# A change to a kernel

A Trainium2 kernel in raw Bass. Each change is traced through the code before it is run; then its result is given, and at the end why.

## The inputs

From the reference program:

~~~python
kernel_name = 'mk_recurrent_d2_jaxref_r8_05c400'
~~~

The reference program's inputs, by name, type and shape:

~~~text
L0_attn_X: float32 [4, 1024, 128]
L0_attn_W_qkv: float32 [128, 3072]
L0_attn_W_out: float32 [1024, 128]
L0_ffn_router_w: float32 [8, 128]
L0_ffn_w_fc: float32 [8, 512, 128]
L0_ffn_w_proj: float32 [8, 128, 512]
L0_ffn_shared_fc: float32 [512, 128]
L0_ffn_shared_proj: float32 [128, 512]
L1_attn_dt: float32 [64]
L1_attn_A: float32 [64]
L1_attn_Bmat: float32 [128, 64]
L1_attn_C: float32 [64, 128]
L1_attn_D: float32 [128]
L1_attn_norm_w: float32 [128]
L1_ffn_w_gate: float32 [352, 128]
L1_ffn_w_up: float32 [352, 128]
L1_ffn_w_down: float32 [128, 352]
~~~

## The kernel

This version passes the check below. Parts that the changes do not touch are left out, as marked.

~~~python
import concourse.bass as bass
from concourse import mybir
from contextlib import ExitStack
F32 = mybir.dt.float32
F32R = mybir.dt.float32r
U32 = mybir.dt.uint32
ALU = mybir.AluOpType
ACT = mybir.ActivationFunctionType
AX = mybir.AxisListType
B, T, D = 4, 1024, 128
NT = B * T
P = 128
TILES = NT // P
TPB = T // P
CH = 512
NCH = NT // CH
H, DH = 16, 64
PAIRS = H // 2
# ... lines 19 to 25 stand in the diff
IB = [(0, 128), (128, 128), (256, 96)]
# ... lines 27 to 29 left out
def attention_early(nc, ctx, g):
    sb, pb, sem = g.scope(ctx)
    g.qkv = sb("qkv_raw", [P, PAIRS, 3, 2 * DH], F32)
    g.wout = sb("wout_raw", [P, PAIRS, D], F32)
    g.w_hi = sb("w_hi", [P, 2, 2 * DH], F32R)
    g.w_lo = sb("w_lo", [P, 2, 2 * DH], F32R)
    g.wv_hi = sb("wv_hi", [P, PAIRS, 2 * DH], F32R)
    g.wv_lo = sb("wv_lo", [P, PAIRS, 2 * DH], F32R)
    g.wo = [sb(f"wo{i}", [P, D], F32) for i in range(2)]
# ... lines 39 to 44 stand in the diff
    g.V = [sb(f"V{p}", [P, TPB, 2 * DH], F32) for p in range(2)]
    g.attn_w_in = sem("attn_w_in")
# ... lines 47 to 50 left out
def rest_of_w_qkv(nc, g, src):
    nc.gpsimd.tensor_tensor(g.w_lo[:, :, :].rearrange("p c d -> p (c d)"), src,
                            g.w_hi[:, :, :].rearrange("p c d -> p (c d)").bitcast(F32), ALU.subtract).then_inc(g.wlo_staged, 1)
def layer0_norm_and_router(nc, ctx, g):
    sb, pb, sem = g.scope(ctx)
    x_tok = g.x_tok[:, :].rearrange("p (n d) -> p n d", d=D)
# ... lines 57 to 74 left out
    before = sb("before", [P, P], F32)
    ones = sb("ln_ones", [P, P], F32)
# ... lines 77 to 83 stand in the diff
    fills = sb("fills", [P, E], F32)
    ends = sb("ends", [P, E], F32)
# ... lines 86 to 93 left out
    ps_lg = [pb(f"ps_lg{i}", [P, TPB * E]) for i in range(2)]
    ps_n = [pb(f"ps_n{i}", [P, TILES * E]) for i in range(2)]
    x_in = [sem(f"x_in{b}") for b in range(B)]
    consts_in = sem("consts_in")
    zeros_done = sem("zeros_done")
    zeroed = sem("zeroed")
    mh_done = sem("mh_done")
    stats_done = sem("stats_done")
    var_done = sem("var_done")
    rstd_done = sem("rstd_done")
    xn_done = sem("xn_done")
    xt_ready = sem("xt_ready")
    hi_done = sem("hi_done")
    lo_done = sem("lo_done")
# ... lines 108 to 117 left out
    def cols(b):
        return slice(b * T, (b + 1) * T)
    with nc.Block() as block:
        @block.sync
        def _(sp):
            for b in range(B):
                sp.dma_start(x_tok[:, tiles(b), :], g.inp["X"][b].rearrange("(n p) d -> p n d", p=P)).then_inc(x_in[b], 16)
                if b == 0:
                    for dst, src in ((g.ident, "ident_d"), (rw_raw, "router_wT"), (iota8, "iota8_d"), (before, "before_d"),
                                     (tile_no, "tile_no_d"), (row_no, "row_no_d")):
                        sp.dma_start(dst[:, :], g.inp[src]).then_inc(consts_in, 16)
                    sp.dma_start(carry[:, :, :], g.inp["carry_d"]).then_inc(consts_in, 16)
# ... lines 130 to 135 stand in the diff
                sp.dma_start(rows[k], zeros[:, :]).then_inc(zeroed, 16)
            sp.wait_ge(zeroed, 64)
        @block.gpsimd
        def _(pool):
            nc.gpsimd.memset(mhalf[:, :], -0.5).then_inc(mh_done, 1)
            pool.wait_ge(mh_done, 1)
            for b in range(B):
                pool.wait_ge(var_done, b + 1)
                nc.gpsimd.tensor_tensor(rstd[:, b, :], var_eps[:, b, :], mhalf[:, :], ALU.pow).then_inc(rstd_done, 1)
                if b == 0:
                    nc.gpsimd.memset(ones[:, :], 1.0).then_inc(mh_done, 1)
                    nc.gpsimd.memset(zeros[:, :], 0.0).then_inc(zeros_done, 1)
            pool.wait_ge(rstd_done, B)
            pool.wait_ge(mh_done, 2)
            pool.wait_ge(zeros_done, 1)
            nc.gpsimd.memset(g.ones_r[:, :].bitcast(F32), 1.0).then_inc(g.preset, 1)
            nc.gpsimd.memset(g.mxw[:, :, :], 0.0).then_inc(g.preset, 1)
            nc.gpsimd.memset(g.V[1][:, TPB - 2:TPB, :], 0.0).then_inc(g.preset, 1)
            nc.gpsimd.memset(g.probs[:, :, :, :], 0.0).then_inc(g.preset, 1)
# ... lines 155 to 157 left out
            pool.sem_inc(g.add_done, ADD0 - 1)
# ... lines 159 to 162 left out
        def _(act):
# ... lines 164 to 170 stand in the diff
            nc.scalar.activation(g.w_hi[:, :, :], g.qkv[:, 0, 0:2, :], ACT.Copy).then_inc(g.w_staged, 1)
            act.wait_ge(gap_done, B)
            nc.scalar.activation(ratio[:, :], gap[:, :], ACT.Exp).then_inc(ratio_done, 1)
        @block.vector
        def _(v):
# ... lines 176 to 198 left out
            def low(b):
                v.wait_ge(hi_done, b + 1)
                nc.vector.tensor_tensor(g.xl[:, cols(b)], ps_t[b % 2][:, :], g.xh[:, cols(b)].bitcast(F32), ALU.subtract).then_inc(lo_done, 1)
# ... lines 202 to 271 left out
        def _(pe):
# ... lines 273 to 300 left out
            pe.wait_ge(picks_done, B)
# ... lines 302 to 305 left out
def expert_tiles(nc, ctx, g, routed):
    sb, pb, sem = g.scope(ctx)
# ... lines 308 to 338 stand in the diff
    ps_o = [pb(f"{tag}ps_o{i}", [P, CH]) for i in range(NO)]
# ... lines 340 to 349 stand in the diff
    hi_done = sem(tag + "hi_done")
    lo_done = sem(tag + "lo_done")
    down_done = sem(tag + "down_done")
    o_done = sem(tag + "o_done")
    y_ready = sem(tag + "y_ready")
# ... lines 355 to 366 stand in the diff
        gate_done = sem("gate_done")
    def is_int(i, value):
        return isinstance(i, int) and i == value
# ... lines 370 to 378 stand in the diff
        return near(i, q, NB)
    def turns(eng, body):
        body(0)
        if LAST > 1:
# ... lines 383 to 402 stand in the diff
                pe.wait_ge(x_in[s], i * 16 + 16)
# ... lines 404 to 419 stand in the diff
                    xh, xl = x_hi[s % NX][:, :], x_lo[s % NX][:, :]
# ... lines 421 to 427 left out
                nc.tensor.matmul(z, wl[:, w], xh, start=False, stop=True).then_inc(z_ready, 1)
# ... lines 429 to 440 stand in the diff
                nc.tensor.matmul(o, wh[:, w], h_hi[:, q % NH, :], start=j == 0, stop=False)
                nc.tensor.matmul(o, wl[:, w], h_hi[:, q % NH, :], start=False, stop=False)
                nc.tensor.matmul(o, wh[:, w], h_lo[:, q % NH, :], start=False, stop=j == FT - 1).then_inc(down_done, 1)
            def token_rows(i, s):
                pe.wait_ge(o_done, NO + i * NS + s + 1)
                pe.wait_ge(y_done, i * NS + s + 1)
# ... lines 447 to 454 stand in the diff
                        tokens(*tile(i, s + 1))
                    if blk(i, q - LAG):
# ... lines 457 to 489 stand in the diff
            def relu(i, q):
                act.wait_ge(z_ready, i * NB + q + 1)
                act.wait_ge(sq_done, i * NB + q + 1)
                nc.scalar.activation(r[:, q % NZ, :], ps_z[q % NZ][:, :], ACT.Relu).then_inc(relu_done, 1)
            def high(i, q):
                act.wait_ge(sq_done, NZ + i * NB + q + 1)
                act.wait_ge(down_done, i * NB + q + 1)
                nc.scalar.activation(h_hi[:, q % NH, :], r2[:, q % NH, :], ACT.Copy).then_inc(hi_done, 1)
            def result(i, s):
                act.wait_ge(down_done, NH + (i * NS + s + 1) * FT)
                if routed:
                    act.wait_ge(y_ready, i * NS + s + 1)
                    dst = oT[s % NO][:, :]
# ... lines 503 to 650 stand in the diff
    KT = T // P
# ... lines 652 to 657 stand in the diff
    P0 = 2
    PRESETS = 6
    HEADS = [slice(x * DH, (x + 1) * DH) for x in range(2)]
    qkv, wout, w_hi, w_lo, wv_hi, wv_lo, wo = g.qkv, g.wout, g.w_hi, g.w_lo, g.wv_hi, g.wv_lo, g.wo
    probs, psum_k, mask, ones, ones_r, mxw, V = g.probs, g.psum_k, g.mask, g.ones, g.ones_r, g.mxw, g.V
    w_in, preset, w_staged, wlo_staged, add_done = g.attn_w_in, g.preset, g.w_staged, g.wlo_staged, g.add_done
# ... lines 664 to 670 left out
    raw = sb("attn_raw", [P, CH], F32)
# ... lines 672 to 678 stand in the diff
    ps_v = pb("ps_v", [P, CH])
    ps_x = pb("ps_x", [P, CH])
# ... lines 681 to 690 left out
    xa_done = sem("xa_done")
    xv_done = sem("xv_done")
    rden_done = sem("rden_done")
    picked = sem("picked")
# ... lines 695 to 700 stand in the diff
    LIST = [name for names in VISIT for name in names]
    FIRST = ["K0", "Q0", "K1", "V0", "V1", "Q1", "V2", "max0", "V3"]
    FIRST_MAX = {"Q0": range(0, 4), "K1": range(4, KT)}
    LAST = ["out0", "den1", "out1"]
# ... lines 705 to 737 left out
    with nc.Block() as block:
        @block.sync
# ... lines 740 to 745 stand in the diff
                n = i * 2
                sp.wait_ge(v_ready, n * 2 + 1)
                move(1)
# ... lines 749 to 756 stand in the diff
                names = FIRST if n is None else LAST if n is N else LIST
# ... lines 758 to 908 left out
        def _(act):
# ... lines 910 to 914 left out
            def read(n, name, par):
# ... lines 916 to 918 left out
                if name[0] in "KQ":
                    nc.scalar.activation((k_hi if name[0] == "K" else q_hi)[par][:, chunk(name)], ps_x[:, :], ACT.Copy).then_inc(hi_done, 1)
                elif name[0] == "V":
                    two = int(name[1]) + (0 if n is None else 2 - 2 * par)
                    rows = V_next[:, two * 2:two * 2 + 2, :].rearrange("p t d -> p (t d)")
                    if n is not None and two == 0:
                        act.wait_ge(v_moved[1], n // 2 * 16 + 16)
# ... lines 926 to 931 stand in the diff
            act.wait_ge(preset, PRESETS)
            nc.scalar.activation(warm[:, :], ones[:, 0:1], ACT.Exp)
            act.sem_inc(p_done, P0)
            for name in FIRST:
                read(None, name, 0)
                if name == "V2":
                    nc.scalar.activation(w_hi[:, :, :], qkv[:, 1, 0:2, :], ACT.Copy).then_inc(w_staged, 1)
            for n, par in pairs(act):
                for t in range(STEPS):
# ... lines 941 to 953 left out
                    if p == VISITS // 2:
                        act.wait_ge(attn_done, n * 2 + 2)
# ... lines 956 to 961 stand in the diff
            read(N, "den1", 0)
        @block.gpsimd
        def _(pool):
# ... lines 965 to 981 stand in the diff
# ... lines 982 to 995 left out
        def _(v):
# ... lines 997 to 1005 left out
            def low(n, name, par):
                hi, lo = (k_hi, k_lo) if name[0] == "K" else (q_hi, q_lo)
                v.wait_ge(hi_done, rounded(n, name))
                nc.vector.tensor_tensor(lo[par][:, chunk(name)], ps_x[:, :], hi[par][:, chunk(name)].bitcast(F32), ALU.subtract).then_inc(xv_done, 1)
            def shifts(n, name):
                hf = int(name[3])
                v.wait_ge(x_ready, nth(n, name))
                nc.vector.tensor_tensor(shift[hf][:, :].rearrange("p (j q) -> p j q", j=4),
                                        ps_x[:, 0:P].unsqueeze(1).to_broadcast([P, 4, P]),
                                        mask[:, :].unsqueeze(2).to_broadcast([P, 4, P]), ALU.mult).then_inc(shift_done, 1)
                v.wait_ge(shift_done, 1 if n is None else n * 2 + (2 if hf else 3))
                v.sem_inc(xv_done, 1)
            def inverse(n, hf, part):
                cols = slice(part * P, (part + 1) * P)
                v.wait_ge(xa_done, reads(n, f"den{hf}"))
# ... lines 1021 to 1026 stand in the diff
                v.wait_ge(raw_done, k)
                nc.vector.tensor_tensor(attn[:, :], raw[:, :], rden[:, :], ALU.mult).then_inc(attn_done, 1)
            def add_out(n, name):
                pair = (n + N - 1) % N
# ... lines 1031 to 1037 stand in the diff
                if name[0] in "KQ":
                    low(None, name, 0)
# ... lines 1040 to 1045 left out
            for n, par in pairs(v):
# ... lines 1047 to 1069 left out
                step(9)
# ... lines 1071 to 1076 stand in the diff
                step(13)
# ... lines 1078 to 1114 left out
def layer1(nc, ctx, g):
    sb, pb, sem = g.scope(ctx)
# ... lines 1117 to 1121 left out
    LAST = NCH - 1
# ... lines 1123 to 1172 left out
    ps_x = ps_a[:, 0:CH]
# ... lines 1174 to 1177 left out
    x_in = [sem(f"x1_in{b}") for b in range(B)]
    c_in = sem("l1_consts_in")
    w_in = sem("l1_weights_in")
# ... lines 1181 to 1194 left out
    y_ready = sem("y_ready")
    y_done = sem("y_done")
# ... lines 1197 to 1217 left out
    o_done = sem("o_done")
    stored = sem("stored")
    def rows(b):
        return slice(b * TPB, (b + 1) * TPB)
    def blocks(ap):
        return ap.rearrange("p (n k) -> p n k", k=BLK)
# ... lines 1224 to 1233 left out
    def first(c):
# ... lines 1235 to 1248 left out
    with nc.Block() as block:
# ... lines 1250 to 1266 left out
        def _(pool):
# ... lines 1268 to 1314 left out
            def body(c):
                n = streams_before(c)
                if not first(c):
                    pool.wait_ge(hT_ready, c)
                for i, end in enumerate((A_END, 2 * QS if no_input(c) else B_END)):
                    pool.wait_ge(q_step, steps_before(c) + end)
                    scaled(hq[:, i * HT:(i + 1) * HT, :].rearrange("p t (n k) -> p (t n) k", k=BLK), q_h[i],
                           n + i).then_inc(hq_done, 1)
                    if i == 0 and not last(c):
                        hidden(c + 1, 0)
                        hidden(c + 1, 1)
                if not no_input(c):
                    quantised_input(c + 3, steps_before(c) + X_END, n + 2)
            chunks(body)(pool)
        @block.scalar
        def _(act):
# ... lines 1331 to 1334 left out
            def weights():
                act.wait_ge(wT_ready, 1)
                for k in range(2):
                    nc.scalar.activation(wT_gu[:, k * INNER:(k + 1) * INNER], ps_c[:, k * CH:k * CH + INNER], ACT.Copy)
                for j, (lo, n) in enumerate(IB):
                    ins = nc.scalar.activation(wT_dn[0:n, j, :], ps_d[0:n, j * P:(j + 1) * P], ACT.Copy)
                ins.then_inc(wT_done, 1)
# ... lines 1342 to 1364 left out
            def gate(c):
                act.wait_ge(dn_ready, c + 1)
                if not first(c):
                    act.wait_ge(pr2_done, c)
                nc.scalar.activation(g1[:, :], ps_x, ACT.Silu).then_inc(g1_done, 1)
# ... lines 1370 to 1395 left out
            def body(c):
                if not first(c):
                    gate(c - 1)
                if not no_hidden(c):
                    input_T(c + 2)
                if first(c):
                    recurrence(0)
                if not no_result(c):
                    finish(c - 2)
                act.wait_ge(hT_ready, c + 1)
                for j, (lo, n) in enumerate(IB):
                    ins = nc.scalar.activation(hqT[0:n, j, :], ps_h[j][0:n, :], ACT.Copy)
                ins.then_inc(hT_done, 1)
                if not no_hidden(c):
                    gate_up(c + 2)
                if first(c):
                    recurrence(1)
# ... lines 1413 to 1417 left out
        def _(v):
# ... lines 1419 to 1436 left out
            def moments(b):
# ... lines 1438 to 1442 left out
                gate = g.gate[:, b * T:(b + 1) * T]
# ... lines 1444 to 1488 left out
            def body(c):
                hA, hB = ((h[:, bass.ds(c % 2, 1), i * HT:(i + 1) * HT, :].rearrange("p a t (n k) -> p (a t n) k", k=BLK),
                           *(a[:] for a in q_h[i])) for i in range(2))
                v.wait_ge(h_done, c * TC + HT)
                if not first(c):
                    v.wait_ge(hq_done, 2 * c - 1)
                quantise(nc, v, q_step, steps_before(c), [hA])
                if not no_result(c):
                    gated(c - 2)
                v.wait_ge(h_done, c * TC + TC)
                if not first(c):
                    v.wait_ge(hq_done, 2 * c)
                if no_input(c):
                    quantise(nc, v, q_step, steps_before(c) + QS, [hB])
                else:
                    v.wait_ge(xq_done, c + 3)
                    quantise(nc, v, q_step, steps_before(c) + QS, [hB, (input_rows(c + 3), *(a[:] for a in q_x))])
                if first(c):
                    states_of(1)
# ... lines 1508 to 1520 left out
        def _(pe):
# ... lines 1522 to 1528 left out
            def weights():
                pe.wait_ge(wq_done, 2)
                pe.wait_ge(ud_done, 1)
                for k in range(2):
                    for j, (lo, n) in enumerate(IB):
                        nc.tensor.transpose(ps_c[:, k * CH + lo:k * CH + lo + n], wq_gu[0:n, 3 * k + j, :], g.ident[0:n, 0:n])
                for j, (lo, n) in enumerate(IB):
                    ins = nc.tensor.transpose(ps_d[0:n, j * P:(j + 1) * P], wq_dn[:, lo:lo + n], g.ident[:, :])
                ins.then_inc(wT_ready, 1)
            def state_inputs(b):
# ... lines 1539 to 1550 left out
                for k in range(HALF):
                    cols = slice(k * CH, (k + 1) * CH)
# ... lines 1553 to 1567 left out
            def token_rows(c):
                pe.wait_ge(pr2_done, c + 1)
                for t in range(TC):
                    o = ps_o[:, t * P:(t + 1) * P]
                    nc.tensor.matmul(o, pr2[:, t * P:(t + 1) * P], g.ident[:, :], start=True, stop=False)
                    ins = nc.tensor.matmul(o, g.ident[:, :], x1[:, bass.ds(c * TC + t, 1), :].rearrange("p a d -> p (a d)"), start=False, stop=True)
                ins.then_inc(o_ready, 1)
# ... lines 1575 to 1597 left out
            def body(c):
# ... lines 1599 to 1633 left out
        def sb(name, shape, dt):
            return ctx.enter_context(nc.sbuf_tensor(name, shape, dt))
        def pb(name, shape):
            return ctx.enter_context(nc.psum_tensor(name, shape, F32))
        def sem(name):
            return ctx.enter_context(nc.semaphore(name))
        return sb, pb, sem
def program(nc, args, out):
# ... lines 1642 to 1649 stand in the diff
        g.x_tok = sb("x_tok", [P, NT], F32)
        g.gate = g.x_tok
# ... lines 1652 to 1671 left out
def layouts(np, a):
    c = np.ascontiguousarray
    def both(fc, proj):
        n = fc.shape[0]
        up = fc.transpose(0, 2, 1)
        dn = proj.transpose(0, 2, 1).reshape(n, FT, P, D).transpose(0, 2, 1, 3).reshape(n, P, FF)
        return c(np.concatenate([up, dn], axis=2).reshape(n * P, 2 * FF))
    wq = a["L0_attn_W_qkv"].reshape(D, PAIRS, 2 * DH, 3)
    carry = np.ones((P, E, TILES), np.float32)
    carry[:, :, 0] = 0.0
    mask = np.zeros((2, DH, 4), np.float32)
    for j in range(4):
        mask[:, j, j] = -1.0
    return {
# ... lines 1686 to 1694 left out
        "shared_d": both(a["L0_ffn_shared_fc"][None], a["L0_ffn_shared_proj"][None]),
# ... lines 1696 to 1701 stand in the diff
        "C_d": c(np.concatenate([a["L1_attn_C"]] * 2)),
# ... lines 1703 to 1721 left out
~~~

## The check

Each version is built for the chip and then run in the instruction-level simulator with its race detector on. The run must end, and the outputs must be finite and agree with the reference within bounds. A version can fail by a data race, a semaphore race, a deadlock, NaN or inf, wrong values, a read of memory that it has not written, or a refusal by the build. The simulator fills memory that was never written with NaN and refuses most reads of bytes that still belong to an earlier tile. The race detector takes semaphore waits and drains, with what follows from them, as order. Queue order serves between TensorE's matmuls and transposes, except in the row-tile case below; on another engine it does not order a compute instruction's write after an earlier compute instruction's read, whatever the distance. It also counts as data races, when nothing orders them, two engines on one PSUM bank and 32-partition quadrant, reads included; two matmuls from different row tiles of one tiling mode into one bank and quadrant; and two Pool instructions in which different Q7 cores both read or both write the same 16 partitions, the cores being counted from each operand's start partition. A wait on an engine's compute instruction covers its earlier compute instructions. Most reads of SBUF or PSUM bytes last written under another tensor's name are refused, padding included.

## Change 1, to the kernel above

~~~diff
--- before.py
+++ after.py
@@ -19,7 +19,8 @@
 RING = 8
 ADD0 = 8
 E, FF = 8, 512
-ROUTED = -(-(2 * NT // CH + E - 1) // 4) * 4
+ROUTED = 2 * NT // CH + E - 1
+ROW = D + 1
 FT = FF // P
 S = 64
 INNER = 352
@@ -39,6 +40,7 @@
     g.probs = sb("probs", [P, RING, 2, CH], F32)
     g.psum_k = [sb(f"psum_k{h}", [P, 2, CH], F32) for h in range(2)]
     g.mask = sb("mask", [P, 4], F32)
+    g.place = sb("place", [P, 2, TILES], U32)
     g.ones = sb("ones", [P, DH], F32)
     g.ones_r = sb("ones_r", [P, P], F32R)
     g.mxw = sb("mxw", [P, 2, DH], F32)
@@ -77,7 +79,7 @@
     carry = sb("carry", [P, E, TILES], F32)
     tile_no = sb("tile_no", [P, ROUTED], F32)
     row_no = sb("row_no", [P, 1], F32)
-    zeros = sb("zeros", [P, ROUTED * CH * D // P // 4], F32)
+    zeros = sb("zeros", [P, ROUTED * CH * ROW // P // 4], F32)
     in_tile = sb("in_tile", [P, E, TILES], F32)
     up_to = sb("up_to", [P, E, TILES], F32)
     count = sb("count", [P, E], U32)
@@ -130,6 +132,7 @@
             sp.dma_start(g.qkv[:, :, :, :], g.inp["qkv_d"]).then_inc(g.attn_w_in, 16)
             sp.dma_start(g.wout[:, :, :], g.inp["wout_d"]).then_inc(g.attn_w_in, 16)
             sp.dma_start(g.mask[:, :], g.inp["mask_d"]).then_inc(g.attn_w_in, 16)
+            sp.dma_start(g.place[:, :, :], g.inp["place_d"]).then_inc(g.attn_w_in, 16)
             sp.wait_ge(zeros_done, 1)
             rows = g.rows[:, :].rearrange("(k p n) d -> k p (n d)", k=4, p=P)
             for k in range(4):
@@ -164,7 +167,7 @@
             for b in range(B):
                 act.wait_ge(xt_ready, b + 1)
                 nc.scalar.activation(g.xh[:, cols(b)], ps_t[b % 2][:, :], ACT.Copy).then_inc(hi_done, 1)
-            act.wait_ge(g.attn_w_in, 48)
+            act.wait_ge(g.attn_w_in, 64)
             nc.scalar.activation(g.wo[0][:, :], g.wout[:, 0, :], ACT.Copy)
             nc.scalar.activation(g.wo[1][:, :], g.wout[:, 1, :], ACT.Copy)
             nc.scalar.activation(g.wv_hi[:, :, :], g.qkv[:, :, 2, :], ACT.Copy)
@@ -308,31 +311,37 @@
     tag = "r_" if routed else "s_"
     NTI = ROUTED if routed else NCH
     NS = 4
-    NI = NTI // NS
+    NI = -(-NTI // NS)
     NB = NS * FT
     LAST = NI - 1
+    NTL = NTI - LAST * NS
+    NBL = NTL * FT
     LAG = 5
     SPLIT = 2
     NZ = 4
     NH = 8
     NO = 2
-    NW = 2 if routed else 1
+    NW = NS if routed else 1
     NX = 2
     r = sb(tag + "relu", [P, NZ, CH], F32)
     r2 = sb(tag + "relu2", [P, NH, CH], F32)
     h_hi = sb(tag + "h_hi", [P, NH, CH], F32R)
     h_lo = sb(tag + "h_lo", [P, NH, CH], F32R)
-    w_raw = [sb(f"{tag}w_raw{s}", [P, 2 * FF], F32) for s in range(NS if routed else 1)]
-    w_hi = [sb(f"{tag}w_hi{s}", [P, 2 * FF], F32R) for s in range(NW)]
-    w_lo = [sb(f"{tag}w_lo{s}", [P, 2 * FF], F32R) for s in range(NW)]
     if routed:
+        w = [sb(f"{tag}w{s}", [P, 4 * FF], F32R) for s in range(NS)]
+        w_hi = [t[:, 0:2 * FF] for t in w]
+        w_lo = [t[:, 2 * FF:4 * FF] for t in w]
         w_row = [sb(f"{tag}w_row{s}", [P, 1], U32) for s in range(NS)]
-        x_raw = [sb(f"{tag}x_raw{s}", [P, CH // P, D], F32) for s in range(NS)]
+        x_raw = [sb(f"{tag}x_raw{s}", [P, CH // P, ROW], F32) for s in range(NS)]
         x_hi = [sb(f"{tag}x_hi{s}", [P, CH], F32R) for s in range(NX)]
         x_lo = [sb(f"{tag}x_lo{s}", [P, CH], F32R) for s in range(NX)]
         oT = [sb(f"{tag}oT{s}", [P, CH], F32) for s in range(NO)]
         y_row = [sb(f"{tag}y_row{s}", [P, CH // P, D], F32) for s in range(NS)]
+        y_at = [sb(f"{tag}y_at{s}", [P, CH // P, 1], U32) for s in range(NS)]
     else:
+        w_raw = sb("s_w_raw", [P, 2 * FF], F32)
+        w_hi = [sb("s_w_hi", [P, 2 * FF], F32R)]
+        w_lo = [sb("s_w_lo", [P, 2 * FF], F32R)]
         oT_all = sb("s_oT", [P, NT], F32)
         y = [sb(f"y{k}", [P, TILES, D], F32) for k in range(2)]
     ps_z = [pb(f"{tag}ps_z{i}", [P, CH]) for i in range(NZ)]
@@ -340,10 +349,6 @@
     ps_2 = pb(tag + "ps_2", [P, 2 * CH])
     ps_x, ps_y = ps_2[:, 0:CH], ps_2[:, CH:2 * CH]
     w_in = [sem(f"{tag}w_in{s}") for s in range(NS if routed else 1)]
-    uphi_done = sem(tag + "uphi_done")
-    dnhi_done = sem(tag + "dnhi_done")
-    uplo_done = sem(tag + "uplo_done")
-    dnlo_done = sem(tag + "dnlo_done")
     z_ready = sem(tag + "z_ready")
     relu_done = sem(tag + "relu_done")
     sq_done = sem(tag + "sq_done")
@@ -355,12 +360,18 @@
     if routed:
         x_in = [sem(f"x_in{s}") for s in range(NS)]
         row_done = sem("row_done")
+        at_done = sem("at_done")
+        places_begun = sem("places_begun")
+        store_begun = sem("store_begun")
+        weights_begun = sem("weights_begun")
         xt_ready = sem("xt_ready")
         xhi_done = sem("xhi_done")
         xlo_done = sem("xlo_done")
         y_done = sem("y_done")
         y_out = [sem(f"y_out{s}") for s in range(NS)]
     else:
+        whi_done = sem("s_whi_done")
+        wlo_done = sem("s_wlo_done")
         y_in = [[sem(f"y_in{b}{k}") for k in range(2)] for b in range(B)]
         sum_step = sem("sum_step")
         sum_done = sem("sum_done")
@@ -370,9 +381,11 @@
     def near(i, k, n):
         if k < 0:
             return None if is_int(i, 0) else (i - 1, k + n)
-        if k >= n:
-            return None if is_int(i, LAST) else (i + 1, k - n)
-        return i, k
+        if is_int(i, LAST):
+            return (i, k) if k < n * NTL // NS else None
+        return (i, k) if k < n else (i + 1, k - n)
+    def blocks(i):
+        return range(NBL if is_int(i, LAST) else NB)
     def tile(i, s):
         return near(i, s, NS)
     def blk(i, q):
@@ -383,20 +396,33 @@
             with eng.Fori(1, LAST) as i:
                 body(i)
         body(LAST)
+    def batch_at(i, s):
+        t = i * NS + s
+        return t // 2 - 2 if t % 2 == 0 and t >= 4 else None
     with nc.Block() as block:
         @block.sync
         def _(sp):
             if not routed:
-                sp.dma_start(w_raw[0][:, :], g.inp["shared_d"]).then_inc(w_in[0], 16)
+                sp.dma_start(w_raw[:, :], g.inp["shared_d"]).then_inc(w_in[0], 16)
+                for b in range(B):
+                    for k in range(2):
+                        first = 1 + k * NT + b * T
+                        sp.dma_start(y[k][:, b * TPB:(b + 1) * TPB, :],
+                                     g.results[first:first + T, :].rearrange("(n p) d -> p n d", p=P)).then_inc(y_in[b][k], 16)
                 return
             def load(i, s):
                 sp.dma_start(x_raw[s][:, :, :], g.rows[bass.ds((i * NS + s) * CH, CH), :].rearrange("(n p) d -> p n d", p=P)).then_inc(x_in[s], 16)
+            def reload(i, s):
+                sp.wait_ge(xt_ready, (i - 1) * NS + s + 1)
+                sp.wait_ge(at_done, (i - 1) * NS + s + 1)
+                load(i, s)
             for s in range(NS):
                 load(0, s)
-            with sp.Fori(1, NI) as i:
+            with sp.Fori(1, LAST) as i:
                 for s in range(NS):
-                    sp.wait_ge(xt_ready, (i - 1) * NS + s + 1)
-                    load(i, s)
+                    reload(i, s)
+            for s in range(NTL):
+                reload(LAST, s)
         @block.tensor
         def _(pe):
             def tokens(i, s):
@@ -404,16 +430,16 @@
                 if not (is_int(i, 0) and s == 0):
                     pe.wait_ge(xlo_done, i * NS + s)
                 for t in range(CH // P):
-                    ins = nc.tensor.transpose(ps_x[:, t * P:(t + 1) * P], x_raw[s][:, t, :], g.ident[:, :])
+                    ins = nc.tensor.transpose(ps_x[:, t * P:(t + 1) * P], x_raw[s][:, t, 0:D], g.ident[:, :])
                 ins.then_inc(xt_ready, 1)
             def up(i, q):
                 s, j = divmod(q, FT)
                 if j == 0:
                     if routed:
                         pe.wait_ge(xlo_done, i * NS + s + 1)
-                        pe.wait_ge(uplo_done, i * NS + s + 1)
+                        pe.wait_ge(w_in[s], i * 16 + 16)
                     elif is_int(i, 0) and s == 0:
-                        pe.wait_ge(uplo_done, 1)
+                        pe.wait_ge(wlo_done, 1)
                 pe.wait_ge(relu_done, i * NB + q + 1)
                 w = slice(j * P, (j + 1) * P)
                 if routed:
@@ -429,12 +455,8 @@
             def down(i, q):
                 s, j = divmod(q, FT)
                 if j == 0:
-                    if routed:
-                        pe.wait_ge(dnlo_done, i * NS + s + 1)
-                    elif is_int(i, 0) and s == 0:
-                        pe.wait_ge(dnlo_done, 1)
                     pe.wait_ge(o_done, i * NS + s + 1)
-                pe.wait_ge(lo_done, NH + i * NB + q + 1)
+                pe.wait_ge(lo_done, i * NB + q + 1)
                 w = slice(FF + j * P, FF + (j + 1) * P)
                 wh, wl = w_hi[s % NW], w_lo[s % NW]
                 o = ps_o[s % NO][:, :]
@@ -447,8 +469,15 @@
                 for t in range(CH // P):
                     ins = nc.tensor.transpose(ps_y[:, t * P:(t + 1) * P], oT[s % NO][:, t * P:(t + 1) * P], g.ident[:, :])
                 ins.then_inc(y_ready, 1)
+            def shared_rows(b):
+                pe.wait_ge(o_done, NO + 2 * b + 2)
+                if b:
+                    pe.wait_ge(sum_step, b)
+                for t in range(TPB):
+                    ins = nc.tensor.transpose(ps_2[:, t * P:(t + 1) * P], oT_all[:, b * T + t * P:b * T + (t + 1) * P], g.ident[:, :])
+                ins.then_inc(y_ready, 1)
             def body(i):
-                for q in range(NB):
+                for q in blocks(i):
                     s, j = divmod(q, FT)
                     up(i, q)
                     if routed and j == 0 and tile(i, s + 1):
@@ -457,33 +486,23 @@
                         down(*blk(i, q - LAG))
                     if routed and j == 0 and tile(i, s - 3):
                         token_rows(*tile(i, s - 3))
+                    if not routed and j == 0 and batch_at(i, s) is not None:
+                        shared_rows(batch_at(i, s))
             pe.sem_inc(down_done, NH)
             pe.sem_inc(y_ready, NO)
             if routed:
                 tokens(0, 0)
             turns(pe, body)
-            for q in range(NB - LAG, NB):
+            for q in range(NBL - LAG, NBL):
                 down(LAST, q)
             if routed:
-                for s in range(NS - 3, NS):
+                for s in range(NTL - 3, NTL):
                     token_rows(LAST, s)
                 return
-            for b in range(B):
-                pe.wait_ge(o_done, NO + 2 * b + 2)
-                if b:
-                    pe.wait_ge(sum_step, b)
-                for t in range(TPB):
-                    ins = nc.tensor.transpose(ps_2[:, t * P:(t + 1) * P], oT_all[:, b * T + t * P:b * T + (t + 1) * P], g.ident[:, :])
-                ins.then_inc(y_ready, 1)
+            for b in range(2, B):
+                shared_rows(b)
         @block.scalar
         def _(act):
-            def weights(i, s, part):
-                cols = slice(part * FF, (part + 1) * FF)
-                if part == 0:
-                    act.wait_ge(w_in[s], i * 16 + 16)
-                elif not (is_int(i, 0) and s < NW):
-                    act.wait_ge(down_done, NH + (i * NS + s - NW + 1) * FT)
-                nc.scalar.activation(w_hi[s % NW][:, cols], w_raw[s][:, cols], ACT.Copy).then_inc((uphi_done, dnhi_done)[part], 1)
             def tokens(i, s):
                 act.wait_ge(xt_ready, i * NS + s + 1)
                 nc.scalar.activation(x_hi[s % NX][:, :], ps_x, ACT.Copy).then_inc(xhi_done, 1)
@@ -503,148 +522,138 @@
                 else:
                     dst = oT_all[:, bass.ds((i * NS + s) * CH, CH)]
                 nc.scalar.activation(dst, ps_o[s % NO][:, :], ACT.Copy).then_inc(o_done, 1)
-            def store(i, s):
-                act.wait_ge(y_done, i * NS + s + 2)
-                act.dma_start(g.results[bass.ds((i * NS + s) * CH, CH), :].rearrange("(n p) d -> p n d", p=P), y_row[s][:, :, :]).then_inc(y_out[s], 16)
+            def token_rows(i, s):
+                act.wait_ge(y_ready, NO + i * NS + s + 1)
+                if not is_int(i, 0):
+                    act.wait_ge(y_out[s], i * 64)
+                nc.scalar.activation(y_row[s][:, :, :].rearrange("p t d -> p (t d)"), ps_y, ACT.Copy).then_inc(y_done, 1)
+            def gate(b):
+                act.wait_ge(sum_done, b + 1)
+                rows = g.gate[:, b * TPB * D:(b + 1) * TPB * D]
+                nc.scalar.activation(rows, rows, ACT.Silu).then_inc(gate_done, 1)
             def body(i):
-                for q in range(NB):
+                for q in blocks(i):
                     s, j = divmod(q, FT)
                     relu(i, q)
                     if blk(i, q - SPLIT):
                         high(*blk(i, q - SPLIT))
                     if routed and j == 0 and tile(i, s + 1):
                         tokens(*tile(i, s + 1))
-                    if routed and j == 1 and tile(i, s + 1):
-                        weights(*tile(i, s + 1), 0)
-                    if routed and j == 2:
-                        if not (is_int(i, 0) and s == 0):
-                            weights(i, s, 1)
-                        if tile(i, s - 3):
-                            store(*tile(i, s - 3))
+                    if routed and j == 1 and tile(i, s - 3):
+                        token_rows(*tile(i, s - 3))
                     if j == 3 and tile(i, s - 2):
                         result(*tile(i, s - 2))
             act.sem_inc(relu_done, NZ)
             act.sem_inc(o_done, NO)
             if routed:
+                act.sem_inc(y_done, 1)
                 tokens(0, 0)
-            weights(0, 0, 0)
-            weights(0, 0, 1)
+            else:
+                act.wait_ge(w_in[0], 16)
+                nc.scalar.activation(w_hi[0][:, :], w_raw[:, :], ACT.Copy).then_inc(whi_done, 1)
             turns(act, body)
-            for q in range(NB - SPLIT, NB):
+            for q in range(NBL - SPLIT, NBL):
                 high(LAST, q)
-            for s in range(NS - 2, NS):
+            for s in range(NTL - 2, NTL):
                 result(LAST, s)
             if routed:
-                for s in range(NS - 3, NS):
-                    store(LAST, s)
-                for s in range(NS):
-                    act.wait_ge(y_out[s], 16 * NI)
+                for s in range(NTL - 3, NTL):
+                    token_rows(LAST, s)
                 return
             for b in range(B):
-                act.wait_ge(sum_done, b + 1)
-                rows = g.gate[:, b * TPB * D:(b + 1) * TPB * D]
-                nc.scalar.activation(rows, rows, ACT.Silu).then_inc(gate_done, 1)
+                gate(b)
         @block.gpsimd
         def _(pool):
             if not routed:
-                for b in range(B):
-                    for k in range(2):
-                        for t in range(b * TPB, (b + 1) * TPB):
-                            nc.gpsimd.indirect_dma_start(y[k][:, t, :], None, g.results[:, :],
-                                                         bass.IndirectOffsetOnAxis(ap=g.pos[:, k, t:t + 1], axis=0)).then_inc(y_in[b][k], 16)
                 return
             def weight_rows(i, s):
                 if not is_int(i, 0):
-                    pool.wait_ge(dnlo_done, (i - 1) * NS + s + 1)
+                    pool.wait_ge(down_done, NH + ((i - 1) * NS + s + 1) * FT)
                 nc.gpsimd.tensor_copy(w_row[s][:, :], g.tile_w[:, bass.ds(i * NS + s, 1)]).then_inc(row_done, 1)
             def weights(s):
-                nc.gpsimd.indirect_dma_start(w_raw[s][:, :], None, g.inp["experts_d"],
+                nc.gpsimd.indirect_dma_start(w[s][:, :].bitcast(F32), None, g.w_split[:, :],
                                              bass.IndirectOffsetOnAxis(ap=w_row[s][:, 0:1], axis=0)).then_inc(w_in[s], 16)
-            def body(i):
-                for q in range(NB):
-                    s, j = divmod(q, FT)
+            def places(i, s):
+                pool.wait_ge(x_in[s], i * 16 + 16)
+                if not is_int(i, 0):
+                    pool.wait_ge(y_out[s], i * 64)
+                pool.sem_inc(places_begun, 1)
+                nc.gpsimd.tensor_copy(y_at[s][:, :, :], x_raw[s][:, :, D:ROW].bitcast(U32)).then_inc(at_done, 1)
+            def store(i, s):
+                pool.wait_ge(at_done, i * NS + s + 1)
+                pool.wait_ge(y_done, i * NS + s + 2)
+                pool.sem_inc(store_begun, 1)
+                for t in range(CH // P):
+                    nc.gpsimd.indirect_dma_start(g.results[:, :], bass.IndirectOffsetOnAxis(ap=y_at[s][:, t, 0:1], axis=0),
+                                                 y_row[s][:, t, :], None).then_inc(y_out[s], 16)
+            def turn(i):
+                for s in range(NTL if is_int(i, LAST) else NS):
                     ahead = tile(i, s + NS - 1)
-                    if j == 2 and ahead:
+                    if ahead:
+                        weight_rows(*ahead)
                         pool.wait_ge(row_done, ahead[0] * NS + ahead[1] + 1)
-                    pool.wait_ge(relu_done, NZ + i * NB + q + 1)
-                    pool.wait_ge(lo_done, i * NB + q + 1)
-                    nc.gpsimd.tensor_tensor(r2[:, q % NH, :], r[:, q % NZ, :], r[:, q % NZ, :], ALU.mult).then_inc(sq_done, 1)
-                    if j == 1 and ahead:
-                        weight_rows(*ahead)
-                    if j == 2 and ahead:
+                        pool.sem_inc(weights_begun, 1)
                         weights(ahead[1])
-            pool.sem_inc(sq_done, NZ)
+                    if tile(i, s - 3):
+                        store(*tile(i, s - 3))
+                    places(i, s)
             for s in range(NS - 1):
                 weight_rows(0, s)
             pool.wait_ge(row_done, NS - 1)
             for s in range(NS - 1):
                 weights(s)
-            turns(pool, body)
+            turns(pool, turn)
+            for s in range(NTL - 3, NTL):
+                store(LAST, s)
+            for s in range(NS):
+                pool.wait_ge(y_out[s], 64 * (NI if s < NTL else LAST))
         @block.vector
         def _(v):
-            def rest(i, s, part):
-                cols = slice(part * FF, (part + 1) * FF)
-                v.wait_ge((uphi_done, dnhi_done)[part], i * NS + s + 1)
-                nc.vector.tensor_tensor(w_lo[s % NW][:, cols], w_raw[s][:, cols], w_hi[s % NW][:, cols].bitcast(F32),
-                                        ALU.subtract).then_inc((uplo_done, dnlo_done)[part], 1)
             def tokens(i, s):
                 v.wait_ge(xhi_done, i * NS + s + 1)
                 nc.vector.tensor_tensor(x_lo[s % NX][:, :], ps_x, x_hi[s % NX][:, :].bitcast(F32), ALU.subtract).then_inc(xlo_done, 1)
             def square(i, q):
                 v.wait_ge(relu_done, NZ + i * NB + q + 1)
-                v.wait_ge(lo_done, i * NB + q + 1)
                 nc.vector.tensor_tensor(r2[:, q % NH, :], r[:, q % NZ, :], r[:, q % NZ, :], ALU.mult).then_inc(sq_done, 1)
             def low(i, q):
                 v.wait_ge(hi_done, i * NB + q + 1)
                 nc.vector.tensor_tensor(h_lo[:, q % NH, :], r2[:, q % NH, :], h_hi[:, q % NH, :].bitcast(F32), ALU.subtract).then_inc(lo_done, 1)
-            def token_rows(i, s):
-                v.wait_ge(y_ready, NO + i * NS + s + 1)
-                if not is_int(i, 0):
-                    v.wait_ge(y_out[s], i * 16)
-                nc.vector.tensor_copy(y_row[s][:, :, :].rearrange("p t d -> p (t d)"), ps_y).then_inc(y_done, 1)
-            def body(i):
-                for q in range(NB):
-                    s, j = divmod(q, FT)
-                    if not routed:
-                        square(i, q)
-                    if blk(i, q - SPLIT):
-                        low(*blk(i, q - SPLIT))
-                    if not routed:
-                        continue
-                    if j == 0 and tile(i, s + 1):
-                        tokens(*tile(i, s + 1))
-                    if j == 1 and tile(i, s + 1):
-                        rest(*tile(i, s + 1), 0)
-                    if j == 1 and tile(i, s - 3):
-                        token_rows(*tile(i, s - 3))
-                    if j == 2 and not (is_int(i, 0) and s == 0):
-                        rest(i, s, 1)
-            v.sem_inc(lo_done, NH)
-            if routed:
-                v.sem_inc(y_done, 1)
-                tokens(0, 0)
-            else:
-                v.sem_inc(sq_done, NZ)
-            rest(0, 0, 0)
-            rest(0, 0, 1)
-            turns(v, body)
-            for q in range(NB - SPLIT, NB):
-                low(LAST, q)
-            if routed:
-                for s in range(NS - 3, NS):
-                    token_rows(LAST, s)
-                return
             gate = g.gate[:, :].rearrange("p (t d) -> p t d", d=D)
-            for b in range(B):
+            def weighted(b):
                 v.wait_ge(y_ready, NO + b + 1)
                 for k in range(2):
-                    v.wait_ge(y_in[b][k], TPB * 16)
+                    v.wait_ge(y_in[b][k], 16)
                     for t in range(b * TPB, (b + 1) * TPB):
                         other = ps_2[:, t % TPB * P:(t % TPB + 1) * P] if k == 0 else gate[:, t, :]
                         ins = nc.vector.scalar_tensor_tensor(gate[:, t, :], y[k][:, t, :], g.weight[:, k, t:t + 1], other, ALU.mult, ALU.add)
                     ins.then_inc((sum_step, sum_done)[k], 1)
                     if k == 0:
                         v.wait_ge(sum_step, b + 1)
+            def body(i):
+                for q in blocks(i):
+                    s, j = divmod(q, FT)
+                    square(i, q)
+                    if blk(i, q - SPLIT):
+                        low(*blk(i, q - SPLIT))
+                    if not routed:
+                        if j == 0 and batch_at(i, s) is not None:
+                            weighted(batch_at(i, s))
+                        continue
+                    if j == 0 and tile(i, s + 1):
+                        tokens(*tile(i, s + 1))
+            v.sem_inc(sq_done, NZ)
+            if routed:
+                tokens(0, 0)
+            else:
+                v.wait_ge(whi_done, 1)
+                nc.vector.tensor_tensor(w_lo[0][:, :], w_raw[:, :], w_hi[0][:, :].bitcast(F32), ALU.subtract).then_inc(wlo_done, 1)
+            turns(v, body)
+            for q in range(NBL - SPLIT, NBL):
+                low(LAST, q)
+            if routed:
+                return
+            for b in range(2, B):
+                weighted(b)
 def layer0_attention(nc, ctx, g):
     sb, pb, sem = g.scope(ctx)
     N = B * PAIRS
@@ -652,6 +661,8 @@
     STEPS = 2 * KT
     VISITS = STEPS // 2
     SCALE = DH ** -0.5
+    QW = 2 * FF * E // N
+    QUARTERS = 2 * FF // QW
     EARLY = 3
     PARTS = 4
     ADDS = KT - 1
@@ -672,7 +683,10 @@
     attn = sb("attn", [P, CH], F32)
     mxh = sb("mxh", [P, 2, 4, 2], F32)
     warm = sb("warm", [P, 1], F32)
-    x_rows = sb("x_rows", [P, D], F32)
+    x_rows = sb("x_rows", [P, 2, ROW], F32)
+    we = sb("we_raw", [P, QW], F32)
+    we_hi = sb("we_hi", [P, QW], F32R)
+    we_lo = sb("we_lo", [P, QW], F32R)
     at_rows = sb("at_rows", [P, 2, 1], U32)
     ps_s = [pb(f"ps_s{i}", [P, 2, CH]) for i in range(2)]
     ps_m = pb("ps_m", [P, 2, CH])
@@ -695,6 +709,10 @@
     scattered = sem("scattered")
     attn_done = sem("attn_done")
     xs_in = sem("xs_in")
+    we_in = sem("we_in")
+    we_hi_done = sem("we_hi_done")
+    we_lo_done = sem("we_lo_done")
+    we_out = sem("we_out")
     v_moved = [sem(f"v_moved{p}") for p in range(2)]
     VISIT = [("out0", "K0"), ("den1", "Q0"), ("max1", "V0"), ("K1",), ("out1",), ("den0", "Q1"), ("max0", "V1"), ()]
     LATE = ("K1", "out1")
@@ -740,6 +758,14 @@
         def _(sp):
             def move(p):
                 sp.dma_start(V[p][:, :, :], V_next[:, :, p * 2 * DH:(p + 1) * 2 * DH]).then_inc(v_moved[p], 16)
+            def expert_part(n):
+                rows, col = bass.ds(n // QUARTERS * P, P), n % QUARTERS * QW
+                sp.wait_ge(we_lo_done, n + 1)
+                sp.dma_start(g.w_split[rows, bass.ds(col, QW)], we_hi[:, :].bitcast(F32)).then_inc(we_out, 16)
+                sp.dma_start(g.w_split[rows, bass.ds(col + 2 * FF, QW)], we_lo[:, :].bitcast(F32)).then_inc(we_out, 16)
+            def load_part(n):
+                sp.dma_start(we[:, :], g.inp["experts_d"][bass.ds(n // QUARTERS * P, P), bass.ds(n % QUARTERS * QW, QW)]).then_inc(we_in, 16)
+            load_part(0)
             sp.wait_ge(xa_done, AHEAD["a"])
             move(0)
             with sp.Fori(0, N // 2) as i:
@@ -749,8 +775,14 @@
                 batch = bass.ds((n + 2) // PAIRS % B * T, T)
                 sp.dma_start(xs_hi[:, :].bitcast(F32), g.xh[:, batch].bitcast(F32)).then_inc(xs_in, 16)
                 sp.dma_start(xs_lo[:, :].bitcast(F32), g.xl[:, batch].bitcast(F32)).then_inc(xs_in, 16)
+                expert_part(n)
+                load_part(n + 1)
+                expert_part(n + 1)
+                load_part((n + 2) % N)
                 sp.wait_ge(xa_done, reads(n + 1, "V1"))
                 move(0)
+            sp.wait_ge(we_in, (N + 1) * 16)
+            sp.wait_ge(we_out, N * 32)
         @block.tensor
         def _(pe):
             def bank_free(n, name):
@@ -926,6 +958,11 @@
                     nc.scalar.activation(rows, ps_x[:, :], ACT.Copy).then_inc(xa_done, 1)
                 else:
                     nc.scalar.activation(den[:, :], ps_x[:, :], ACT.Copy).then_inc(xa_done, 1)
+            def expert_part(n):
+                act.wait_ge(we_in, n * 16 + 16)
+                if not (isinstance(n, int) and n == 0):
+                    act.wait_ge(we_out, n * 32)
+                nc.scalar.activation(we_hi[:, :], we[:, :], ACT.Copy).then_inc(we_hi_done, 1)
             def keep_values(k):
                 act.wait_ge(v_ready, k)
                 nc.scalar.activation(raw[:, :], ps_v[:, :], ACT.Copy).then_inc(raw_done, 1)
@@ -956,6 +993,8 @@
                         keep_values(n * 2 + 2)
                     for name in VISIT[p][1:]:
                         read(n, name, 1 - par)
+                    if p == VISITS // 2:
+                        expert_part(n)
                     if p == VISITS - 1:
                         stage(n, par)
             keep_values(N * 2 + 1)
@@ -965,17 +1004,18 @@
             pool.wait_ge(w_staged, 2)
             rest_of_w_qkv(nc, g, qkv[:, 1, 0:2, :].rearrange("p c d -> p (c d)"))
             def pick(n):
-                nc.gpsimd.tensor_copy(x_rows[:, :], g.x_tok[:, bass.ds(n * D, D)]).then_inc(picked, 1)
+                nc.gpsimd.tensor_copy(x_rows[:, :, 0:D], g.x_tok[:, bass.ds(n * D, D)].unsqueeze(1).to_broadcast([P, 2, D])).then_inc(picked, 1)
+                nc.gpsimd.tensor_copy(x_rows[:, :, D:ROW].bitcast(U32), g.place[:, :, bass.ds(n, 1)]).then_inc(picked, 1)
                 nc.gpsimd.tensor_copy(at_rows[:, :, :], g.pos[:, :, bass.ds(n, 1)]).then_inc(picked, 1)
             def scatter(k):
                 nc.gpsimd.indirect_dma_start(g.rows[:, :], bass.IndirectOffsetOnAxis(ap=at_rows[:, k, 0:1], axis=0),
-                                             x_rows[:, :], None).then_inc(scattered, 16)
+                                             x_rows[:, k, :], None).then_inc(scattered, 16)
             pick(0)
             for n, par in pairs(pool):
                 for t in range(STEPS):
                     hf, kt = divmod(t, KT)
                     if t == 1:
-                        pool.wait_ge(picked, n * 2 + 2)
+                        pool.wait_ge(picked, n * 3 + 3)
                     if kt == 1:
                         pool.wait_ge(x_ready, nth(n, "den1") if hf else nth(n, "den0") - len(LIST))
                     if kt:
@@ -1021,6 +1061,9 @@
                 ins = nc.vector.reciprocal(rden[:, cols], den[:, cols])
                 if part == PARTS - 1:
                     ins.then_inc(rden_done, 1)
+            def expert_part(n):
+                v.wait_ge(we_hi_done, n + 1)
+                nc.vector.tensor_tensor(we_lo[:, :], we[:, :], we_hi[:, :].bitcast(F32), ALU.subtract).then_inc(we_lo_done, 1)
             def normalise(n, hf):
                 k = n * 2 + (1 if hf else 2)
                 v.wait_ge(rden_done, k)
@@ -1031,7 +1074,7 @@
                 v.wait_ge(x_ready, nth(n, name))
                 tok = bass.ds(pair // PAIRS * T + int(name[3]) * CH, CH)
                 nc.vector.tensor_tensor(g.sT[:, tok], ps_x[:, :], g.sT[:, tok], ALU.add).then_inc(xv_done, 1)
-            v.wait_ge(w_in, 48)
+            v.wait_ge(w_in, 64)
             v.wait_ge(preset, PRESETS)
             nc.vector.memset(attn[:, :], 0.0).then_inc(attn_done, 1)
             for name in FIRST:
@@ -1071,6 +1114,7 @@
                 add_out(n, "out1")
                 step(10)
                 step(11)
+                expert_part(n)
                 inverse(n, 0, 0)
                 step(12)
                 low(n, "Q1", nxt)
@@ -1642,8 +1686,9 @@
     g = Shared(nc)
     g.inp = args
     g.out = out
-    g.rows = nc.dram_tensor("rows", (ROUTED * CH, D), F32, kind="Internal").ap()
-    g.results = nc.dram_tensor("results", (ROUTED * CH, D), F32, kind="Internal").ap()
+    g.rows = nc.dram_tensor("rows", (ROUTED * CH, ROW), F32, kind="Internal").ap()
+    g.w_split = nc.dram_tensor("w_split", (E * P, 4 * FF), F32, kind="Internal").ap()
+    g.results = nc.dram_tensor("results", (1 + 2 * NT, D), F32, kind="Internal").ap()
     with ExitStack() as ctx:
         sb, pb, sem = g.scope(ctx)
         g.ident = sb("ident", [P, P], F32)
@@ -1696,6 +1741,7 @@
         "qkv_d": c(wq.transpose(0, 1, 3, 2)),
         "wout_d": c(a["L0_attn_W_out"].reshape(PAIRS, P, D).transpose(1, 0, 2)),
         "mask_d": c(mask.reshape(P, 4)),
+        "place_d": c(1 + np.arange(2 * NT, dtype=np.uint32).reshape(2, TILES, P).transpose(2, 0, 1)),
         "dt_d": c(np.tile(a["L1_attn_dt"], 2).reshape(P, 1)),
         "A_d": c(np.tile(a["L1_attn_A"], 2).reshape(P, 1)),
         "Bmat_d": c(a["L1_attn_Bmat"]),
~~~

### Trace

1. The diff, in order.
- Constants: `ROUTED` 24 → 23, `ROW` = 129.
- `g.place` [P,2,32] U32, loaded on `attn_w_in`, whose total goes 48 → 64. `zeros` is resized.
- Expert tiles: ragged last turn (`NTL`, `NBL`, `near`, `blocks`). `w[s]` holds hi and lo halves, filled from DRAM `w_split`. `x_raw` gains a column and `y_at` is new.
- The square moves from Pool to Vector in the routed phase, and the `lo_done` preset goes. The `ps_y` copy moves from Vector to Scalar. Results are scattered by Pool.
- Shared tiles: `y` is loaded by plain DMAs, and two batches of sums enter the turns.
- Attention: `we`, `we_hi`, `we_lo` with four semaphores, two-row `x_rows`, three `picked` increments.
- DRAM: `rows` (11776,129), `w_split` (1024,2048), `results` (8193,128), `place_d`.

2. Sizes. `ROUTED` = 16+7 = 23, which bounds sum ceil(c/512) over 8 experts with 8192 entries in all. `rows` in four parts: 11776/(4·128) = 23 rows of 129 = 2967 floats. `zeros` has 23·512·129/128/4 = 2967, which matches.

3. Ragged turns. Routed: `NI` = 6, `LAST` = 5, `NTL` = 3, `NBL` = 12. `near(5,k,4)` admits k<3 and `near(5,k,16)` k<12. At loop i=4, s=3, `ahead` is (5,2), a real tile; at i=5, s=0 it is `tile(5,3)` = None. Downs in the last body reach q=11-5=6, and the tail takes 7..11. Highs reach 9, the tail takes 10 and 11. Results in the body reach (5,0), the tail takes 1 and 2. Token rows reach (4,3), the tail takes 0..2. Nothing is skipped or doubled. Shared: `NI` = 2 and no Fori, so `batch_at` sees only integers: t=4 gives b=0, t=6 gives b=1, and the tail does 2 and 3.

4. Is `r2` overwritten before its old readers finish, now that `square` has lost its `lo_done` wait? Slot q%8 was read by `high(q-8)` and `low(q-8)`. Vector queue order does not serve for `low`. PE issues `up(q)` after `down(q-6)`, which waited `lo_done` ≥ q-5. `z_ready`, then relu, then `pe`-derived `relu_done` ≥ 4+q+1 reach `square(q)`. So `low(q-6)` and all earlier ones are complete by waits, and `low` had waited `hi_done`. Reading `r2` in `low` follows `hi_done`, and `high` waited `sq_done` ≥ NZ+q+1. `r` is protected by relu's `sq_done` wait. `h_lo` is protected through `hi_done`, whose `high(q)` waited for `down(q-8)`. Closed. `pe.wait_ge(lo_done, i * NB + q + 1)` agrees with the preset removed.

5. Weights. `weight_rows(i,s)` waits `down_done` ≥ NH+((i-1)·4+s+1)·4, all downs of the slot's former tile. PE had waited for that slot's `w_in`, so `w_row[s]` is free too. `row_done` before the gather is 4 for tile (0,3), with three copies before and one then. `up` waits `w_in[s]` ≥ 16i+16. Bytes are w_hi|w_lo, each 1024 wide, as the attention stores put them at `col` and `col + 2*FF`. Closed.

6. Attention splitting. `QW` = 1024·8/32 = 256, `QUARTERS` = 4, 32 parts for N=32. Part 0: load gives `we_in` 16, Scalar rounds at visit 4, Vector subtracts after step 11, SP stores twice, and `we_out` becomes 32. SP then loads part 1 after `we_lo_done` 1, so both readers of `we` are done. Part 1: Scalar waits `we_in` 32 and `we_out` 32 before touching `we_hi`. Vector writes `we_lo` only after `we_hi_done` 2, which inherits the store wait. Middle part 16 follows the same pattern, waiting `we_out` 512. Last: load (32)%32 makes 33 loads, and SP waits 33·16 and 32·32. Each semaphore has one generation in flight.

7. Can SP's new waits stall attention? In iteration n it now waits for step 11 of n and of n+1 before `wait_ge(xa_done, reads(n + 1, "V1"))`. V1 belongs to visit 6, steps 12 and 13, later than both. The xs loads come before the new waits. Scalar's visit 4 needs a load and the two stores before it, all issued after step 11 of the previous pair. No cycle.

8. Picks. Each `pick` now gives 3 increments and the wait is `n * 3 + 3`. The two `x_rows` writes cover columns 0..127 and 128. `place` values 1..8192 are U32 to U32, exact even through fp32. `g.place` was covered by Scalar's wait for 64 in the earlier block. The wait protecting `x_rows` against running scatters is in left-out lines; `scattered` still gains two increments of 16 per pair.

9. Slots in routed. SP `reload` waits `xt_ready` and `at_done`, the only readers of `x_raw`. `places(i,s)` waits `y_out[s]` ≥ 64i, reached when the four stores of (i-1,s), issued one turn earlier, have landed. `y_row` is guarded by the same value on Scalar. `y_done` has a preset of 1, so tile t copied reads t+2, which `store` waits. Final waits are 384 for s<3 and 320 for s=3, and 6 and 5 visits match.

10. Tail deadlock? Scalar's `result(5,2)` waits `y_ready` ≥ 23 = preset 2 + 21, that is tile (5,0) transposed. PE's `token_rows(5,0)` needs `y_done` ≥ 21, copies through (4,3), done in Scalar's body. PE `token_rows(5,1)` then waits for Scalar's next copy, which follows `result(5,2)`. It drains. `ps_x` and `ps_y` are separate banks. `ps_y` now has one reader, Scalar, between `y_ready` and `y_done`.

11. Shared. `shared_rows(b)` at tile 2b+4 needs results through tile 2b+1. Scalar issues those at tile 2b+3, j=3, and Vector has passed the needed squares before `weighted(b)`. Later batches wait `sum_step` before reusing `ps_2`. Rows `1 + k*NT + b*T` with (n p) equal `place[p,k,t]` = 1+k·4096+128t+p. Gate writes go to `x_tok`, last used in attention.

12. Scatter destinations. Padding rows carry place 0, so many of the 3584 padded rows write `results[0]`, within one DMA and across DMAs in flight. The Trainium skill's DMA page says duplicates in one scatter leave one writer's data. Row 0 is never read, and padded inputs are zero, so every writer carries the same zeros. Real rows have unique places. Whether the detector resolves indirect destinations to rows and flags row 0 cannot be settled from the printed lines. The base already has two scatters per pair into `g.rows`, with disjoint rows. This stays a risk of a data race.

13. Space. Routed: `w` 32 KiB replaces 16+8+8 KiB, and `x_raw` and `y_at` add 128 B. Attention adds about 3.5 KiB, `place` 256 B. The full total cannot be formed.

14. Weighing. Every slot reuse and count closes. The riskiest new access is the scatter into `results`: its sources close at `pool.wait_ge(y_done, i * NS + s + 2)`, while its shared dump row 0 is harmless in value and uncertain only for the detector. The forecast is a pass, with a data race on row 0 as the main alternative.

Verdict before the run: it passes the check (chance of passing: 70 in 100).

### Result

The version failed with a data race.

~~~text
RaceCondition: Single-core race (core 0)
WRITE(r_w1) without proper synchronization with prior op WRITE(V0) that updates v_moved0 to 272, but this WRITE only waited on v_moved0 >= 256. Both are SDMA packets (numbered per (queue, engine) ring, over the whole run, in the order their producers registered them): prior is packets on HWDGE queue of SP (qSPDynamicHW) engines 0,1,2,3,4,5,6,7,8,9,10,11,12,13,14,15 (#180 on engine 0); current is packets on SWDGE queue 0 (qPoolDynamic) engines 0,1,2,3,4,5,6,7,8,9,10,11,12,13,14,15 (#65 on engine 0): different DMA queues, and nothing but a waited semaphore orders packets across queues. Remedy: w [cut]
Prior Instruction I-680 :  SP DMACopy wait:S[xa_done]>=R[SP_tmp_677] out=[dt.float32@V0_set:[[1024, 128], [128, 8], [1, 128]]] in=[dt.float32@V_next_set:[[2048, 128], [256, 8], [1, 128]]] queue=qSPDynamicHW mode=Copy oob_is_err=True cce_op=AluOpType.bypass single_packet=False ant_dge_precooked=False  update:S[v_moved0]+=16
Current Instruction I-4021 :  PL DMACopy out=[dt.float32@r_w1_set:[[2048, 128], [1, 2048]]] in=[dt.float32@w_split_set:[[2048, 1024], [1, 2048]], dt.uint32@r_w_row1_set:[[1, 128], [1, 1]], R[Pool_last_index_4019]] queue=qPoolDynamic mode=Copy oob_is_err=True cce_op=AluOpType.bypass single_packet=False ant_dge_precooked=False  update:S[r_w_in1]+=16
~~~

## Trying a fix

The message pairs two DMA writes on overlapping bytes: SP's `move(0)` into `V0` takes `v_moved0` to 272, and Pool's gather into `r_w1` knows only 256. SP calls `move(0)` once before the loop and once in each of `N // 2` = 16 turns, so 17·16 = 272. The last copy serves a pair beyond the last, so likely no reader waits for it. The change set this off with `w = [sb(f"{tag}w{s}", ...)]`: the gather now fills that wider tile, on bytes `V0` has released. The remedy is cut, but a wait for 272 before the attention block ends would order the two. SP has the copy in its own stream, beside the closing waits for `we_in` and `we_out`. `v_moved[1]` totals 256, which Scalar's printed wait reaches at n = 30.

~~~diff
--- before.py
+++ after.py
@@ -782,4 +782,5 @@
                 sp.wait_ge(xa_done, reads(n + 1, "V1"))
                 move(0)
+            sp.wait_ge(v_moved[0], (N // 2 + 1) * 16)
             sp.wait_ge(we_in, (N + 1) * 16)
             sp.wait_ge(we_out, N * 32)
~~~

SP ends the attention block only after all 17 copies have landed, and the end of the block passes that on to Pool before its first gather. The count is exactly reachable, SP has issued every copy by then, and no tile or semaphore is added. What remains is what the early stop hid: the scatters whose padding rows share `results[0]`, and the ragged last turn. The row-0 writes weigh most. Chance of passing: 77 in 100.

The patched version failed with a data race.

~~~text
RaceCondition: Single-core race (core 0)
WRITE(results) without proper synchronization with prior op WRITE(results) that updates y_out0 to 144, but this WRITE only waited on y_out0 >= 128. Both are SDMA packets (numbered per (queue, engine) ring, over the whole run, in the order their producers registered them): prior is packets on SWDGE queue 0 (qPoolDynamic) engines 0,1,2,3,4,5,6,7,8,9,10,11,12,13,14,15 (#111 on engine 0); current is packets on SWDGE queue 0 (qPoolDynamic) engines 0,1,2,3,4,5,6,7,8,9,10,11,12,13,14,15 (#112 on engine 0): the two DMAs spray these bytes over their engines differently (or the simulator does not know w [cut]
[cut]
~~~

### A second try, on top of the first

The first fault is gone: the check no longer names `V0`, and the one it hid shows. On `y_out0` a tile adds 4·16 = 64, so two earlier tiles give 128. The prior write reaches 144 = 128 + 16: in `store(2, 0)` it is t = 0, and the next packet number, #112, is likely t = 1. Both scatter into `results` with no wait between. Real rows have unique places, while padding rows keep place 0, so the shared bytes are likely row 0, the risk step 12 named. The message is cut in its ring clause. Equal values do not order the writes. The same slip stands between tiles. One repair is to order each scatter after its predecessor; `store` issues them all, so waits on `y_out` there cover every pair, the tail included.

~~~diff
--- before.py
+++ after.py
@@ -583,6 +583,12 @@
                 pool.wait_ge(at_done, i * NS + s + 1)
                 pool.wait_ge(y_done, i * NS + s + 2)
-                pool.sem_inc(store_begun, 1)
                 for t in range(CH // P):
+                    if t:
+                        pool.wait_ge(y_out[s], i * 64 + t * 16)
+                    elif s:
+                        pool.wait_ge(y_out[s - 1], i * 64 + 64)
+                    elif not is_int(i, 0):
+                        pool.wait_ge(y_out[NS - 1], i * 64)
+                    pool.sem_inc(store_begun, 1)
                     nc.gpsimd.indirect_dma_start(g.results[:, :], bass.IndirectOffsetOnAxis(ap=y_at[s][:, t, 0:1], axis=0),
                                                  y_row[s][:, t, :], None).then_inc(y_out[s], 16)
~~~

Each scatter now starts after the one before has landed, within a tile, from slot to slot and from slot 3 back to slot 0, so row 0 never has two scatters in flight. Every awaited count is reached by scatters already issued, so no cycle arises. Repeated row 0 inside one scatter remains, with equal zeros; the run got past such a scatter only likely. The extra waits need Pool registers, and a later hidden fault could still show. Chance of passing: 79 in 100.

The patched version passed the check.

The run confirms both repairs together; it was not run on a chip. No run tested the store waits without the `v_moved[0]` wait. They cure the second fault, but with more order than it needs: scatters that share no row of `results` also wait for one another, so the overlap of a tile's four scatters, and of neighbouring tiles' scatters, is given up. That row 0 was the shared row stays an inference.

## Why change 1 failed

The first fault turns on a rule that the Trainium skill's DMA page gives: only the full completion count shows that data has landed, and no queue orders a later write after an earlier one. A tile whose data nobody will read is no exception, since its bytes pass to another tile.

The passing kernel has the same unwaited move. Its gathers filled separate 4 KiB `w_raw` tiles. Which tile lay over `V[0]`, and what protected it, is not printed; likely the changed layout exposed the pair.

The second fault falls under the same rule. Within one ring a later write is not ordered after an earlier write, and nothing is ordered across engines. Before the change each tile was stored by one plain DMA to its own rows of `results`, so no two stores met on a row; the shared place 0 of the padding rows ended that.

On a chip a late move could overwrite weights. The intervening work makes that unlikely, but nothing excludes it; not run.

The trace in hindsight. Step 5 closed the weights on slot reuse and never asked who last wrote the bytes under the new `w`. Step 6 followed only the new semaphores, and step 7 quoted the wait before `move(0)` without asking who waits for its completion. Listing the moves against SP's two closing waits would have shown a DMA outstanding when the block ends. The overlap itself needs addresses that are not printed. Step 14's "Every slot reuse and count closes" is therefore false: the last count of `v_moved[0]` was never waited for before its bytes were reused.

Step 9 is loose: the stores of (i-1, s) are issued one tile before `places(i, s)`, not one turn; the count 64i holds.

Step 12's concern was real: the second run stopped at two scatters into `results` with no wait between them. Equal values made row 0 harmless in value, but gave no order. The patched version keeps the shared row and lets only one scatter be in flight. Row 0 can still repeat inside one scatter, where no wait can part the writes; that is harmless here because every writer carries the same zeros and the row is never read.

To carry over. When a change resizes, adds or moves tiles that a later phase writes, by a DMA or an engine, list every DMA of the earlier phase and check that it is ordered before its memory is reused, as by a wait for its last full semaphore count, even where its data is never read. Where several DMAs in flight may write one dump row, wait between them or give each its own row, even when the values are equal.
